# A change to a kernel

A Trainium2 kernel in raw Bass. Each change is traced through the code before it is run; then its result is given, and at the end why.

## The inputs

The reference program's inputs, by name, type and shape:

~~~text
x: float32 [64, 64, 256]
ctx_512: float32 [64, 64, 64]
L0_attn_Wq: float32 [256, 2048]
L0_attn_Wk: float32 [256, 2048]
L0_attn_Wv: float32 [256, 4096]
L0_attn_Wo: float32 [4096, 256]
L0_attn_Wa: float32 [256, 16]
L0_attn_Wb: float32 [256, 16]
L0_attn_qcw: float32 [2048, 4]
L0_attn_qcb: float32 [2048]
L0_attn_kcw: float32 [2048, 4]
L0_attn_kcb: float32 [2048]
L0_attn_vcw: float32 [4096, 4]
L0_attn_vcb: float32 [4096]
L0_ffn_w1: float32 [1024, 256]
L0_ffn_b1: float32 [1024]
L0_ffn_w2: float32 [256, 1024]
L0_ffn_b2: float32 [256]
~~~

## The kernel

This version passes the check below. Parts that the changes do not touch are left out, as marked.

~~~python
from contextlib import ExitStack
import numpy as np
import concourse.bass as bass
from concourse import mybir
ALU = mybir.AluOpType
ACT = mybir.ActivationFunctionType
F32 = mybir.dt.float32
F16 = mybir.dt.float16
AX_X = mybir.AxisListType.X
ds = bass.ds
P = 128
T = 64
E = 256
NB = 64
GT = 512
G = NB * T // GT
NP = GT // P
NH = 16
DK = 128
CD = 64
F = 1024
FB = F // P
WS = 64.0
D8 = 8
BL = 32
AHEAD = 4
NHEADS = G * NH
# ... lines 28 to 33 left out
C_REP = 384
C_GM = C_REP + 256
# ... lines 36 to 50 left out
def build(nc, x, ctxT, ctxR, wall, wo, wab, cw, w1, b1, w2, b2, cst, out):
    ctx = ExitStack()
    with ctx:
        def sb(name, shape, dt=F32):
            return ctx.enter_context(nc.sbuf_tensor(name, shape, dt))
        def sem(name):
            return ctx.enter_context(nc.semaphore(name))
        WH = sb("WH", [P, 2, NH * 512], F16)
        WL = sb("WL", [P, 2, NH * 512], F16)
        WO = sb("WO", [P, 2 * NH, E])
        SCR = sb("SCR", [P, 8192])
        CST = sb("CST", [P, NCST])
        CW = sb("CW", [P, NH, 20])
        AB32 = sb("AB32", [P, 2, 32])
        ABH = sb("ABH", [P, 2, 32], F16)
        ABL = sb("ABL", [P, 2, 32], F16)
        W1 = sb("W1", [P, 2, F], F16)
        W2 = sb("W2", [P, FB, E], F16)
        B1 = sb("B1", [P, FB])
        B2 = sb("B2", [P, E])
        XP = sb("XP", [P, 2, NP, E])
        XN = sb("XN", [P, 2, NP, E])
# ... lines 73 to 82 stand in the diff
        Y = sb("Y", [P, 4, GT])
        KQ = sb("KQ", [P, 2, 2, GT])
        SQ = sb("SQ", [P, GT])
        NEG = sb("NEG", [P, NP, BL])
        U0S = sb("U0S", [P, NP, T])
        M = sb("M", [P, 2, NP, T])
        KN = sb("KN", [P, 2, BL])
# ... lines 90 to 92 left out
        RI = sb("RI", [P, BL])
        KNL = sb("KNL", [P, BL])
# ... lines 95 to 101 stand in the diff
        NBAT = G * 2
        XHD = dram("XHD", [G, P, 4, GT], F16)
        EQD = dram("EQD", [G, P, NH, 256])
        BED = dram("BED", [P, G * 64])
# ... lines 106 to 109 left out
        QND = dram("QND", [NBAT, P, BL])
        X1D = dram("X1D", [G, P, NP, E])
        def scr(lo, n):
            return SCR[:, lo:lo + n]
        V = XN[:, 0].rearrange("p a e -> p (a e)").rearrange("p (b t) -> p b t", t=GT)
        VW = XN[:, 1]
        ZG = XV[:, :, :].rearrange("p c t -> p (c t)").bitcast(F32).rearrange("p (n h) -> p n h", h=32)
        XKF = XK[:, :, :].rearrange("p c t -> p (c t)").bitcast(F32)
# ... lines 118 to 125 stand in the diff
        TERN = Y[:, :, :].rearrange("p b t -> p (b t)")
        GEX = Y[:, 0:2, :].rearrange("p k (n h) -> p k n h", h=NH)
        LTA = Y[:, 2, :].rearrange("p (n h) -> p n h", h=NH)
        LTM = Y[:, 3, :].rearrange("p (n h) -> p n h", h=NH)
        LP = scr(0, 1024).rearrange("p (j i) -> p j i", j=BL)
        LPD = scr(0, 1024 + BL + 1)[:, 0:BL * (BL + 1)].rearrange("p (j i) -> p j i", j=BL)[:, :, 0]
        LY = scr(1024, 1024).rearrange("p (j i) -> p j i", j=BL)
        LYD = scr(1024, 1024 + BL + 1)[:, 0:BL * (BL + 1)].rearrange("p (j i) -> p j i", j=BL)[:, :, 0]
        LT_ = scr(2048, 1024)
        PGK = [scr(3072 + 512 * i, 512) for i in range(2)]
        PGV = [scr(4096 + 512 * i, 512).rearrange("p (a k t) -> p a k t", a=NP, k=2) for i in range(2)]
        PGVF = [scr(4096 + 512 * i, 512) for i in range(2)]
        EN = [scr(5120 + 512 * i, 512).rearrange("p (l t) -> p l t", t=T) for i in range(2)]
# ... lines 139 to 152 stand in the diff
        BANK = [ctx.enter_context(nc.psum_tensor(f"PS{i}", [P, GT], F32)) for i in range(8)]
        PJ = BANK[0:4]
        CH, VWB = BANK[4], BANK[5]
        AC = BANK[6:8]
        psN = CH[:, 0:128].rearrange("p (a t) -> p a t", a=NP)
# ... lines 158 to 175 stand in the diff
        LW = [S[f"ld_w{n}"] for n in range(4)]
        def start_counts(eng, who):
            for n in owned[who].split():
                eng.sem_inc(S[n], 1)
        def at(count):
            return count + 1
# ... lines 182 to 184 left out
        def pairs(h, per=1, more=0):
# ... lines 186 to 215 left out
        def _(sp):
# ... lines 217 to 392 left out
                if ph == 2 and exists(back(k, 8)):
                    load_query_sums(back(k, 8))
# ... lines 395 to 445 stand in the diff
                for p in range(NP):
                    for n in range(2):
                        pool.wait_ge(S["dec_exp"], at(8 * g + 2 * p + n + 1))
                        eq = EQB[g % 2][:, 8 * n:8 * n + 8, p, :]
                        nc.gpsimd.tensor_tensor(eq, eq, CST[:, C_MQ:C_MQ + 64][:, None, :].broadcast_to([P, 8, T]), ALU.mult).then_inc(S["masked"], 1)
            def lanes_begin(k):
                def done(n):
                    pool.wait_ge(S["lane"], batches(k, LANE_OPS, n))
                pool.wait_ge(S["ld_lp"], batches(k, 64, 64))
                pool.wait_ge(S["ld_bl"], batches(k, 64, 64))
                pool.nop(nofuse=True)
                nc.gpsimd.tensor_scalar(KD[:, :], LPD, 1e-24, None, ALU.max).then_inc(S["lane"], 1)
# ... lines 458 to 460 left out
                nc.gpsimd.tensor_tensor(RI[:, :], KD[:, :], MHALF[:, :], ALU.pow).then_inc(S["lane"], 1)
# ... lines 462 to 465 left out
                nc.gpsimd.tensor_tensor(KNL[:, :], KD[:, :], RI[:, :], ALU.mult).then_inc(S["lane"], 1)
                done(5)
                nc.gpsimd.tensor_tensor(RI[:, :], RI[:, :], RI[:, :], ALU.mult).then_inc(S["lane"], 1)
                done(6)
                nc.gpsimd.tensor_tensor(RI[:, :], RI[:, :], BLN[:, :], ALU.mult).then_inc(S["lane"], 1)
                done(7)
                nc.gpsimd.tensor_tensor(LP, LP, RI[:, :][:, :, None].broadcast_to([P, BL, BL]), ALU.mult).then_inc(S["lane"], 1)
# ... lines 473 to 479 left out
                nc.gpsimd.tensor_tensor(LY[:, j + 1:BL, 0:m], LY[:, j + 1:BL, 0:m], t, ALU.subtract).then_inc(S["lane"], 1)
            def lanes_end(k):
                pool.wait_ge(S["lane"], batches(k, LANE_OPS, LANE_OPS - 3))
                nc.gpsimd.tensor_tensor(LY, LY, RI[:, :][:, :, None].broadcast_to([P, BL, BL]), ALU.mult).then_inc(S["lane"], 1)
                pool.wait_ge(S["ld_ql"], batches(k, 16, 16))
                pool.nop(nofuse=True)
                nc.gpsimd.tensor_scalar(QL[:, :], QL[:, :], 1e-24, None, ALU.max).then_inc(S["lane"], 1)
                pool.wait_ge(S["lane"], batches(k, LANE_OPS, LANE_OPS - 1))
                nc.gpsimd.tensor_tensor(QNL[:, :], QL[:, :], MHALF[:, :], ALU.pow).then_inc(S["lane"], 1)
            def squares(k):
                pool.wait_ge(S["silu2"], heads(k, 1, 1))
                pool.wait_ge(S["qs_mm"], heads(k))
                nc.gpsimd.tensor_tensor(SQ[:, :], KQ[:, k[1] % 2, 1, :], KQ[:, k[1] % 2, 1, :], ALU.mult).then_inc(S["sq"], 1)
            def step(v, k):
# ... lines 494 to 500 left out
                    if ph == 7:
                        lanes_end(kb)
# ... lines 503 to 521 stand in the diff
            A_ = nc.scalar
            def split(n):
                act.wait_ge(LW[n % 4], 16 * (n // 4 + 1))
                A_.activation(WH[:, n // 4, (n % 4) * 2048:(n % 4 + 1) * 2048], SCR[:, (n % 4) * 2048:(n % 4 + 1) * 2048],
                              ACT.Copy, scale=WS).then_inc(S["w_hi"], 1)
# ... lines 527 to 588 left out
            def step(v, k):
# ... lines 590 to 609 left out
                if exists(v):
                    silu_v(v, 1)
# ... lines 612 to 637 stand in the diff
            V_ = nc.vector
            dve.wait_ge(S["ld_const"], 80)
            V_.tensor_copy(ABH[:, :, :], AB32[:, :, :]).then_inc(S["conv_scaled"], 1)
            cwv = CW[:, :, :].rearrange("p h (b n) -> p (h b) n", n=5)[:, :, 0:4]
            V_.tensor_scalar(cwv, cwv, 1.0 / WS, None, ALU.mult).then_inc(S["conv_scaled"], 1)
            dve.wait_ge(S["conv_scaled"], 2)
            V_.tensor_tensor(ABL[:, :, :], AB32[:, :, :], ABH[:, :, :], ALU.subtract).then_inc(S["conv_scaled"], 1)
            V_.memset(XB[:, :, :, GT:GT + 1], 0.0).then_inc(S["conv_scaled"], 1)
# ... lines 646 to 662 stand in the diff
                    dve.wait_ge(S["xh_done"], at(2 * g + c + 1))
                    V_.tensor_tensor(XB[:, s, 2 + c, 0:GT], PJ[2 * s + c][:, :], XB[:, s, c, 0:GT], ALU.subtract).then_inc(S["xl_done"], 1)
            def gates_in(g):
                dve.wait_ge(S["gate_mm"], at(g + 1))
                V_.tensor_copy(ZG[:, NP * g:NP * g + NP, :], BANK[4 + g % 2][:, 0:128].rearrange("p (a n) -> p a n", a=NP)).then_inc(S["z_done"], 1)
            for g in range(G):
                s = g % 2
                dve.wait_ge(S[f"ld_x{s}"], at(16 * (g // 2) + 16))
                pair_stats("ln_step", 13 * g, XP[:, s])
                norm_stats("ln_step", 13 * g)
# ... lines 673 to 749 left out
                V_.tensor_tensor(M[:, v[1] % 2], psU, T1[u][:, l0:l0 + 4, :], ALU.mult).then_inc(S["m_done"], 1)
# ... lines 751 to 757 left out
            def residual(g):
                dve.wait_ge(S["out_mm"], at(g * NH + NH))
                dve.wait_ge(S["ld_xa"], at(g * 16 + 16))
                for n in range(2):
                    xv = XP[:, 0, 2 * n:2 * n + 2, :].rearrange("p a e -> p (a e)")
                    V_.tensor_tensor(xv, AC[n][:, :], xv, ALU.add).then_inc(S["xa_done"], 1)
            def step(v, k):
# ... lines 765 to 778 left out
                if exists(k):
                    for m in (1, 2, 3):
# ... lines 781 to 853 stand in the diff
            mm = nc.tensor.matmul
            pe.wait_ge(S["ld_const"], 80)
            pe.wait_ge(S["conv_scaled"], 4)
            def transposes(g):
# ... lines 858 to 861 left out
                for c in range(2):
                    for p in range(NP):
                        ins = nc.tensor.transpose(PJ[2 * s + c][:, P * p:P * p + P], XN[:, s, p, P * c:P * c + P], ident)
                    ins.then_inc(S["tr_done"], 1)
            def gates(g):
# ... lines 867 to 870 left out
                for p in range(NP):
                    for n in range(2):
                        k = 0
                        for c in range(2):
                            for xi, wt in ((c, ABH), (2 + c, ABH), (c, ABL)):
                                o = P * p + 1 - n
                                ins = mm(BANK[4 + s][:, 32 * p + 16 * n:32 * p + 16 * n + 16], XB[:, s, xi, o:o + P], wt[:, c, 16 * n:16 * n + 16],
# ... lines 878 to 885 left out
            for g in range(G):
                for p in range(NP):
                    n0 = NP * g + p
                    pe.wait_ge(S["rhq_done"], at(n0 + 1))
                    if n0 >= 2:
                        pe.wait_ge(S["dec_exp"], at(2 * n0 - 2))
                    for n in range(2):
                        mm(PJ[2 * (p % 2) + n][:, :], CST[:, C_LE:C_LE + 128], RHQ[p % 2][:, 8 * n:8 * n + 8, :].rearrange("p a t -> p (a t)"),
# ... lines 894 to 900 stand in the diff
                pe.wait_ge(S[f"conv{b}"], heads(h, 3))
                n = 0
                w0 = (h[1] % NH) * 512 + WCOL[b]
                for c in range(2):
                    for wt, xi in ((WH, c), (WH, 2 + c), (WL, c)):
                        ins = mm(PJ[b][:, :], wt[:, c, w0:w0 + P], xb[:, xi, :], start=(n == 0), stop=(n == 5))
                        n += 1
                ins.then_inc(S[f"proj{b}"], 1)
            def values(w, half):
                if half == 0:
                    pe.wait_ge(S["silu0"], heads(w, 1, 1))
                    pe.wait_ge(S["silu1"], heads(w, 1, 1))
                pe.wait_ge(S["vw_ev"], heads(w, 2, half))
                for i in range(2):
                    a = 2 * half + i
                    for n in range(2):
                        ins = mm(VWB[:, E * i:E * i + E], V[:, n, P * a:P * a + P], WO[:, 2 * (w[1] % NH) + n, :], start=(n == 0), stop=(n == 1))
# ... lines 918 to 923 left out
            def off_diagonal(v):
# ... lines 925 to 928 left out
                for a in range(NP):
                    for n in range(2):
                        r = 64 * n
                        ins = mm(psN[r + 32:r + 64, a, :], PGV[s][r:r + 32, a, 0, 32:64], EN[u][r:r + 32, l0 + a, 0:32],
# ... lines 933 to 1012 left out
            pe.wait_ge(S["conv0"], at(3 * NHEADS))
            pe.wait_ge(S["conv1"], at(3 * NHEADS))
            pe.wait_ge(S["conv2"], at(3 * NHEADS))
            pe.wait_ge(S["conv3"], at(3 * NHEADS))
# ... lines 1017 to 1097 stand in the diff
    import concourse.bacc as _bacc
# ... lines 1099 to 1101 left out
    x = a["x"].reshape(G, NP, P, E).transpose(0, 2, 1, 3)
    c = a["ctx_512"]
    ctxT = c.reshape(G, 8 * T, CD).transpose(0, 2, 1)
    ctxR = c.reshape(G, 8, T, CD).transpose(0, 2, 1, 3)
    wq = a["L0_attn_Wq"].reshape(E, NH, DK)
    wk = a["L0_attn_Wk"].reshape(E, NH, DK)
    wv = a["L0_attn_Wv"].reshape(E, NH, 2 * DK)
# ... lines 1109 to 1118 left out
    b2 = _np.broadcast_to(a["L0_ffn_b2"][None, :], (P, E))
# ... lines 1120 to 1131 left out
~~~

## The check

Each version is built for the chip and then run in the instruction-level simulator with its race detector on. The run must end, and the outputs must be finite and agree with the reference within bounds. A version can fail by a data race, a semaphore race, a deadlock, NaN or inf, wrong values, a read of memory that it has not written, or a refusal by the build. The simulator fills memory that was never written with NaN and refuses most reads of bytes that still belong to an earlier tile.

## Change 1, to the kernel above

~~~diff
--- before.py
+++ after.py
@@ -73,10 +73,10 @@
         XB = sb("XB", [P, 2, 4, GT + 1], F16)
         XV = sb("XV", [P, 4, GT], F16)
         XK = sb("XK", [P, 4, GT], F16)
-        STT6 = sb("STT6", [P, NP, 6])
-        MV = sb("MV", [P, NP, 2])
-        RSTD = sb("RSTD", [P, NP])
-        VE = sb("VE", [P, NP])
+        STT6 = sb("STT6", [P, 2, NP, 6])
+        MV = sb("MV", [P, 2, NP, 2])
+        RSTD = sb("RSTD", [P, 2, NP])
+        VE = sb("VE", [P, 2, NP])
         MHALF = sb("MHALF", [P, BL])
         PHALF = sb("PHALF", [P, BL])
         MONE = sb("MONE", [P, BL])
@@ -95,7 +95,7 @@
         QNL = sb("QNL", [P, BL])
         ONES = sb("ONES", [P, BL])
         VB = sb("VB", [P, 64, 2, 9])
-        MX = sb("MX", [P, 4, 8])
+        MX = sb("MX", [P, 2, 8])
         SMALL = sb("SMALL", [P, 8])
         def dram(name, shape, dt=F32):
             return nc.dram_tensor(name, shape, dt).ap()
@@ -118,8 +118,6 @@
         LA = XKF[:, 0:512].rearrange("p (n h) -> p n h", h=NH)
         BEA = XKF[:, 512:1024].rearrange("p (g h a) -> p g h a", g=G, a=NP)
         XVF = XV[:, :, :].rearrange("p c t -> p (c t)").bitcast(F32)
-        CT = XVF[0:CD, 0:512]
-        VT = XVF[:, 512:1024].rearrange("p (b c) -> p b c", c=CD)
         WRAW = [KQ[:, :, :, :].rearrange("p s k t -> p (s k t)"), XP[:, :, :, :].rearrange("p s a e -> p (s a e)")]
         EQB = [scr(4096 * i, 4096).rearrange("p (h a t) -> p h a t", h=NH, a=NP) for i in range(2)]
         RHQ = [V.rearrange("p a (h t) -> p (a h) t", t=T), VW.rearrange("p a (h t) -> p (a h) t", t=T)]
@@ -139,14 +137,18 @@
         T1 = [scr(6144 + 512 * i, 512).rearrange("p (l t) -> p l t", t=T) for i in range(2)]
         EQM = [scr(7168 + 256 * i, 256) for i in range(2)]
         QS = [scr(7680 + 128 * i, 128) for i in range(2)]
-        KG = scr(0, 4096).rearrange("p (c b g t) -> p c b g t", c=2, b=8, g=4)
-        ES = scr(4096, 2048).rearrange("p (c r g t) -> p c r g t", c=2, r=4, g=4)
-        PT = scr(6144, 2048).rearrange("p (r q s) -> p r q s", r=4, q=4)
-        H = scr(0, 4096).rearrange("p (f t) -> p f t", f=FB)
-        HH = scr(4096, 2048).bitcast(F16).rearrange("p (f t) -> p f t", f=FB)
-        HL = scr(6144, 2048).bitcast(F16).rearrange("p (f t) -> p f t", f=FB)
-        QT = KQ[:, 0]
-        XF = [XB[:, 0, 2 * i:2 * i + 2, 0:GT] for i in range(2)]
+        WHF, WLF = [w[:, :, :].rearrange("p c n -> p (c n)").bitcast(F32) for w in (WH, WL)]
+        WOF = WO[:, :, :].rearrange("p n e -> p (n e)")
+        KG = [f.rearrange("p (c b g t) -> p c b g t", c=2, b=8, g=4) for f in (scr(0, 4096), WLF[:, 0:4096])]
+        ES = [WLF[:, 4096 + 512 * n:4608 + 512 * n] for n in range(8)]
+        PT = [WHF[:, 512 * n:512 * n + 512].rearrange("p (q s) -> p q s", q=4) for n in range(8)]
+        HH = WHF[:, 4096:6144].bitcast(F16).rearrange("p (f t) -> p f t", f=FB)
+        HL = WHF[:, 6144:8192].bitcast(F16).rearrange("p (f t) -> p f t", f=FB)
+        H = WOF[:, 0:4096].rearrange("p (f t) -> p f t", f=FB)
+        XC = [WOF[:, 4096 + 1024 * n:5120 + 1024 * n].rearrange("p (a e) -> p a e", e=E) for n in range(3)]
+        VBS = [VB, scr(4096, 1152).rearrange("p (n g d) -> p n g d", g=2, d=9)]
+        VTS = [XVF[:, 512 * n:512 * n + 512].rearrange("p (b c) -> p b c", c=CD) for n in range(2)]
+        QT = [KQ[:, n] for n in range(2)]
         RS = U0S[:, 0, 0:32]
         OB = M[:, 0].rearrange("p a t -> p (a t)").rearrange("p (n d) -> p n d", d=D8)
         ident = CST[:, C_ID:C_ID + 128]
@@ -158,18 +160,17 @@
         psU = CH[:, 128:384].rearrange("p (a t) -> p a t", a=NP)
         psQ = CH[:, 384:512]
         gram = CH[:, :].rearrange("p (a k t) -> p a k t", a=NP, k=2)
-        PT2 = BANK[0:2]
-        SCB = BANK[2:6]
+        SCB, TRB, PVB = BANK[0:2], BANK[2:4], BANK[4:6]
         names = "ld_const ld_wo ld_w0 ld_w1 ld_w2 ld_w3 ld_tern w_split w_hi tern_sum tern_all tern_done zeroed conv_scaled".split()
         owned = {
             "sync": """ld_x0 ld_x1 st_xh0 st_xh1 st_eq0 st_eq1 st_be ld_xv ld_xk ld_eq0 ld_eq1 ld_pv0 ld_pv1 ld_en0 ld_en1 ld_t0 ld_t1
-                       ld_kn0 ld_kn1 st_pg0 st_pg1 st_qs0 st_qs1 ld_lp ld_bl ld_ql st_le ld_xa st_x1 ld_y0 ld_y1 ld_ctx st_out0 st_out1""",
-            "pool": "rstd masked sq lane vb_done rstd2",
-            "act": """xh_done gate_s dec_exp tap0 tap1 tap2 tap3 silu0 silu1 silu2 silu3 vw_ev n_ev qs_ev xh2 exp_done pt_done gelu_done""",
+                       ld_kn0 ld_kn1 st_pg0 st_pg1 st_qs0 st_qs1 ld_lp ld_bl ld_ql st_le ld_xa st_x1 ld_y0 ld_y1 ld_y2 ld_kg0 ld_kg1 ld_vt0 ld_vt1 st_out0 st_out1 st_out2""",
+            "pool": "rstd masked sq lane kg_zero vb_done rstd_a rstd_b hh_done b2_done",
+            "act": """xh_done gate_s dec_exp tap0 tap1 tap2 tap3 silu0 silu1 silu2 silu3 vw_ev n_ev qs_ev qt_done xh2 exp_done pt_done gelu_done""",
             "dve": """ln_step xl_done z_done gate_v rhq_done conv0 conv1 conv2 conv3 m_done pg_done xa_done
-                      ln2 xl2 kg_done mx_done sub_done rs_done ob_done nrm_done hh_done hl_done b2_done x3_done zero_e""",
+                      ln_a ln_b xl2 mx_done sub_done rs_done ob_done nrm_done hl_done x3_done zero_e""",
             "pe": """tr_done gate_mm dec_mm proj0 proj1 proj2 proj3 vw_mm nu_mm qs_mm h_mm out_mm gr_mm
-                     tr2 rep_mm sc_mm pt_mm pv_mm f1_mm f2_mm""",
+                     tr_a tr_b sc_mm pt_mm pv_mm f1_mm f2_mm""",
         }
         names += " ".join(owned.values()).split()
         S = {n: sem(n) for n in names}
@@ -395,51 +396,60 @@
             schedule(sp, step)
             keep(G - 1)
             sp.wait_ge(S["st_x1"], at(16 * G))
-            def group(g, g2, par):
-                one = ds(g, 1)
-                sp.wait_ge(S[f"st_out{par}"], at(g2 * 16))
-                sp.nop(nofuse=True)
-                sp.dma_start(XP[:, par], X1D[one].rearrange("a p n e -> (a p) n e")).then_inc(S[f"ld_y{par}"], 16)
-                sp.wait_ge(S["kg_done"], at(g * 2))
-                sp.wait_ge(S["vb_done"], at(g * 2))
-                sp.nop(nofuse=True)
-                sp.dma_start(CT, ctxT[one].rearrange("a c t -> (a c) t")).then_inc(S["ld_ctx"], 16)
-                sp.dma_start(VT[0:64], ctxR[one].rearrange("a t b c -> (a t) b c")).then_inc(S["ld_ctx"], 16)
-                sp.dma_start(VT[64:128], ctxR[one].rearrange("a t b c -> (a t) b c")).then_inc(S["ld_ctx"], 16)
-            def result(g, par):
-                sp.wait_ge(S["x3_done"], at(g * 2 + 2))
-                sp.nop(nofuse=True)
-                sp.dma_start(out[ds(g, 1)].rearrange("a p n e -> (a p) n e"), XP[:, par]).then_inc(S[f"st_out{par}"], 16)
-            group(0, 0, 0)
-            with sp.Fori(0, G // 2 - 1) as g2:
-                group(g2 * 2 + 1, g2, 1)
-                result(g2 * 2, 0)
-                group(g2 * 2 + 2, g2 + 1, 0)
-                result(g2 * 2 + 1, 1)
-            group(G - 1, G // 2 - 1, 1)
-            result(G - 2, 0)
-            result(G - 1, 1)
-            for par in range(2):
-                sp.wait_ge(S[f"st_out{par}"], at(8 * G))
+            def keys(i):
+                s = i % 2
+                if i < 2:
+                    sp.wait_ge(S["kg_zero"], at(i + 1))
+                else:
+                    sp.wait_ge(S["sc_mm"], at(8 * (i - 1)))
+                for c in range(2):
+                    for r in range(4):
+                        for q in range(4):
+                            row = 32 * r + D8 * q
+                            kv = 4 * c + r
+                            sp.dma_start(KG[s][row:row + D8, c, :, q, :],
+                                         ctxT[i, D8 * kv:D8 * kv + D8, :].rearrange("d (b t) -> d b t", t=T)).then_inc(S[f"ld_kg{s}"], 16)
+            def attended(i):
+                s = i % 2
+                if i >= 2:
+                    sp.wait_ge(S["vb_done"], at(2 * i - 2))
+                for n in range(2):
+                    sp.dma_start(VTS[s][64 * n:64 * n + 64], ctxR[i]).then_inc(S[f"ld_vt{s}"], 16)
+            def rows(i):
+                s = i % 3
+                sp.wait_ge(S[f"st_out{s}"], at(16 * (i // 3)))
+                sp.dma_start(XC[s], X1D[i]).then_inc(S[f"ld_y{s}"], 16)
+            def result(i):
+                s = i % 3
+                sp.wait_ge(S["x3_done"], at(2 * i + 2))
+                sp.dma_start(out[i], XC[s]).then_inc(S[f"st_out{s}"], 16)
+            rows(0)
+            keys(0)
+            attended(0)
+            rows(1)
+            keys(1)
+            attended(1)
+            rows(2)
+            for i in range(G):
+                if i + 2 < G:
+                    keys(i + 2)
+                    attended(i + 2)
+                result(i)
+                if i + 3 < G:
+                    rows(i + 3)
+            for s in range(3):
+                sp.wait_ge(S[f"st_out{s}"], at(16 * ((G - s + 2) // 3)))
         @block.gpsimd
         def _(pool):
             start_counts(pool, "pool")
-            nc.gpsimd.memset(VB[:, :, :, :], 0.0).then_inc(S["zeroed"], 1)
+            nc.gpsimd.memset(MHALF[:, :], -0.5).then_inc(S["zeroed"], 1)
             pool.wait_ge(S["zeroed"], 1)
-            nc.gpsimd.memset(VB[:, :, :, 8:9], 0.0).then_inc(S["zeroed"], 1)
+            nc.gpsimd.memset(ONES[:, :], 1.0).then_inc(S["zeroed"], 1)
             pool.wait_ge(S["zeroed"], 2)
-            nc.gpsimd.memset(VB[0:64, :, 0, 8:9], 1.0).then_inc(S["zeroed"], 1)
-            pool.wait_ge(S["zeroed"], 3)
-            nc.gpsimd.memset(VB[64:128, :, 1, 8:9], 1.0).then_inc(S["zeroed"], 1)
-            pool.wait_ge(S["zeroed"], 4)
-            nc.gpsimd.memset(MHALF[:, :], -0.5).then_inc(S["zeroed"], 1)
-            pool.wait_ge(S["zeroed"], 5)
-            nc.gpsimd.memset(ONES[:, :], 1.0).then_inc(S["zeroed"], 1)
-            pool.wait_ge(S["zeroed"], 6)
             pool.wait_ge(S["ld_const"], 80)
             for g in range(G):
                 pool.wait_ge(S["ln_step"], at(g * 13 + 9))
-                nc.gpsimd.tensor_tensor(RSTD[:, :], VE[:, :], MHALF[:, 0:NP], ALU.pow).then_inc(S["rstd"], 1)
+                nc.gpsimd.tensor_tensor(RSTD[:, 0], VE[:, 0], MHALF[:, 0:NP], ALU.pow).then_inc(S["rstd"], 1)
             pool.wait_ge(S["tern_sum"], 2)
             nc.gpsimd.partition_all_reduce(SMALL[:, 2:4], SMALL[:, 0:2], P, bass.bass_isa.ReduceOp.add).then_inc(S["tern_all"], 1)
             for g in range(G):
@@ -503,19 +513,58 @@
                 if exists(back(k, 1)):
                     squares(back(k, 1))
             schedule(pool, step)
-            with pool.Fori(0, G) as g:
-                pool.wait_ge(S["ld_ctx"], at(g * 48 + 48))
-                pool.wait_ge(S["pv_mm"], at(g * 4))
-                pool.nop(nofuse=True)
+            for s in range(2):
+                pool.wait_ge(S[f"st_pg{s}"], at(16 * (NHEADS // 2)))
+            pool.wait_ge(S["st_le"], at(48 * 2 * G))
+            nc.gpsimd.memset(scr(0, 4096), 0.0).then_inc(S["kg_zero"], 1)
+            for b in range(4):
+                pool.wait_ge(S[f"proj{b}"], at(NHEADS))
+            pool.wait_ge(S["kg_zero"], at(1))
+            nc.gpsimd.memset(WLF[:, 0:4096], 0.0).then_inc(S["kg_zero"], 1)
+            pool.wait_ge(S["kg_zero"], at(2))
+            pool.wait_ge(S["nu_mm"], at(NHEADS))
+            pool.wait_ge(S["m_done"], at(NHEADS))
+            for n in range(2):
+                v = VBS[n]
+                nc.gpsimd.memset(v[:, :, :, :], 0.0).then_inc(S["zeroed"], 1)
+                pool.wait_ge(S["zeroed"], 3 + 3 * n)
+                nc.gpsimd.memset(v[0:64, :, 0, 8:9], 1.0).then_inc(S["zeroed"], 1)
+                pool.wait_ge(S["zeroed"], 4 + 3 * n)
+                nc.gpsimd.memset(v[64:128, :, 1, 8:9], 1.0).then_inc(S["zeroed"], 1)
+                pool.wait_ge(S["zeroed"], 5 + 3 * n)
+            def value_blocks(i):
+                pool.wait_ge(S[f"ld_vt{i % 2}"], at(32 * (i // 2) + 32))
+                if i >= 2:
+                    pool.wait_ge(S["pv_mm"], at(4 * i - 4))
                 for n in range(2):
-                    pool.wait_ge(S["vb_done"], at(g * 2 + n))
-                    pool.nop(nofuse=True)
-                    nc.gpsimd.tensor_copy(VB[64 * n:64 * n + 64, :, n, 0:8],
-                                          VT[64 * n:64 * n + 64, :, :].rearrange("p b (k d) -> p (b k) d", d=D8)).then_inc(S["vb_done"], 1)
-                pool.wait_ge(S["vb_done"], at(g * 2 + 2))
+                    pool.wait_ge(S["vb_done"], at(2 * i + n))
+                    nc.gpsimd.tensor_copy(VBS[i % 2][64 * n:64 * n + 64, :, n, 0:8],
+                                          VTS[i % 2][64 * n:64 * n + 64].rearrange("p b (k d) -> p (b k) d", d=D8)).then_inc(S["vb_done"], 1)
+                pool.wait_ge(S["vb_done"], at(2 * i + 2))
+            def rstd(i, side, ln, done):
+                pool.wait_ge(S[ln], at(13 * i + 9))
+                nc.gpsimd.tensor_tensor(RSTD[:, side], VE[:, side], MHALF[:, 0:NP], ALU.pow).then_inc(S[done], 1)
+            def biased(i):
+                pool.wait_ge(S["ln_b"], at(13 * i + 13))
                 for n in range(2):
-                    pool.wait_ge(S["ln2"], at(g * 26 + 13 * n + 9))
-                    nc.gpsimd.tensor_tensor(RSTD[:, :], VE[:, :], MHALF[:, 0:NP], ALU.pow).then_inc(S["rstd2"], 1)
+                    xv = XC[i % 3][:, 2 * n:2 * n + 2, :]
+                    nc.gpsimd.tensor_tensor(xv, xv, B2[:, :][:, None, :].broadcast_to([P, 2, E]), ALU.add).then_inc(S["b2_done"], 1)
+            def high_parts(i):
+                for f in range(FB):
+                    pool.wait_ge(S["gelu_done"], at(FB * i + f + 1))
+                    if f == 0:
+                        pool.wait_ge(S["f2_mm"], at(FB * i))
+                    nc.gpsimd.tensor_copy(HH[:, f, :], H[:, f, :]).then_inc(S["hh_done"], 1)
+            rstd(0, 0, "ln_a", "rstd_a")
+            value_blocks(0)
+            for i in range(G + 1):
+                if i:
+                    rstd(i - 1, 1, "ln_b", "rstd_b")
+                    high_parts(i - 1)
+                    biased(i - 1)
+                if i + 1 < G:
+                    rstd(i + 1, 0, "ln_a", "rstd_a")
+                    value_blocks(i + 1)
         @block.scalar
         def _(act):
             start_counts(act, "act")
@@ -612,26 +661,46 @@
                 if exists(k):
                     tap(k, 3)
             schedule(act, step)
-            def transposed(g, n):
+            def queries(i):
                 for c in range(2):
-                    act.wait_ge(S["tr2"], at(g * 4 + 2 * n + c + 1))
-                    dst = QT[:, c, :] if n == 0 else XB[:, 0, c, 0:GT]
-                    A_.activation(dst, PT2[c][:, :], ACT.Copy).then_inc(S["xh2"], 1)
-            with act.Fori(0, G) as g:
-                transposed(g, 0)
-                for p in range(NP):
-                    pid = g * NP + p
-                    for r in range(4):
-                        act.wait_ge(S["sub_done"], at(pid * 4 + r + 1))
-                        A_.activation(ES[:, :, r], ES[:, :, r], ACT.Exp, scale=float(D8) ** -0.5).then_inc(S["exp_done"], 1)
-                    for r in range(4):
-                        act.wait_ge(S["pt_mm"], at(pid * 4 + r + 1))
-                        act.wait_ge(S["pv_mm"], at(pid))
-                        A_.activation(PT[:, r], PT2[r % 2][:, :].rearrange("p (q s) -> p q s", q=4), ACT.Copy).then_inc(S["pt_done"], 1)
-                transposed(g, 1)
+                    act.wait_ge(S["tr_a"], at(2 * i + c + 1))
+                    if i >= 2:
+                        act.wait_ge(S["sc_mm"], at(8 * i - 8))
+                    A_.activation(QT[i % 2][:, c, :], TRB[c][:, :], ACT.Copy).then_inc(S["qt_done"], 1)
+            def ffn_rows(i):
+                for c in range(2):
+                    act.wait_ge(S["tr_b"], at(2 * i + c + 1))
+                    act.wait_ge(S["f1_mm"], at(FB * i))
+                    A_.activation(XB[:, 0, c, 0:GT], TRB[c][:, :], ACT.Copy).then_inc(S["xh2"], 1)
+            def exponentials(i, u):
+                for j in range(2):
+                    n = 16 * i + 2 * u + j
+                    act.wait_ge(S["sub_done"], at(n + 1))
+                    A_.activation(ES[n % 8], ES[n % 8], ACT.Exp, scale=float(D8) ** -0.5).then_inc(S["exp_done"], 1)
+            def transposed(i, u):
+                for j in range(2):
+                    n = 16 * i + 2 * u + j
+                    act.wait_ge(S["pt_mm"], at(n + 1))
+                    act.wait_ge(S["pv_mm"], at(4 * i + u // 2 - 1))
+                    A_.activation(PT[n % 8], TRB[j][:, :].rearrange("p (q s) -> p q s", q=4), ACT.Copy).then_inc(S["pt_done"], 1)
+            def gelus(i):
                 for f in range(FB):
-                    act.wait_ge(S["f1_mm"], at(g * FB + f + 1))
-                    A_.activation(H[:, f, :], SCB[f % 4][:, :], ACT.Gelu, bias=B1[:, f:f + 1]).then_inc(S["gelu_done"], 1)
+                    act.wait_ge(S["f1_mm"], at(FB * i + f + 1))
+                    act.wait_ge(S["hl_done"], at(FB * (i - 1) + f + 1 if i else 0))
+                    A_.activation(H[:, f, :], TRB[f % 2][:, :], ACT.Gelu, bias=B1[:, f:f + 1]).then_inc(S["gelu_done"], 1)
+            queries(0)
+            for i in range(G):
+                for u in range(8):
+                    if u == 3 and i:
+                        gelus(i - 1)
+                    if u == 7 and i + 1 < G:
+                        queries(i + 1)
+                    exponentials(i, u)
+                    transposed(i, u)
+                    if u == 1 and i:
+                        ffn_rows(i - 1)
+            ffn_rows(G - 1)
+            gelus(G - 1)
         @block.vector
         def _(dve):
             start_counts(dve, "dve")
@@ -646,17 +715,17 @@
             def pair_stats(done, n0, src):
                 dve.wait_ge(S[done], at(n0))
                 for p in range(NP):
-                    V_.bn_stats(STT6[:, p, :], src[:, p, :]).then_inc(S[done], 1)
+                    V_.bn_stats(STT6[:, 0, p, :], src[:, p, :]).then_inc(S[done], 1)
             def norm_stats(done, n0):
                 dve.wait_ge(S[done], at(n0 + 4))
                 dve.nop(nofuse=True)
                 for p in range(NP):
-                    V_.bn_aggr(MV[:, p, :], STT6[:, p, :]).then_inc(S[done], 1)
+                    V_.bn_aggr(MV[:, 0, p, :], STT6[:, 0, p, :]).then_inc(S[done], 1)
                 dve.wait_ge(S[done], at(n0 + 8))
-                V_.tensor_scalar(VE[:, :], MV[:, :, 1], 1e-5, None, ALU.add).then_inc(S[done], 1)
+                V_.tensor_scalar(VE[:, 0], MV[:, 0, :, 1], 1e-5, None, ALU.add).then_inc(S[done], 1)
             def norm_apply(done, src, dst):
                 for p in range(NP):
-                    V_.tensor_scalar(dst[:, p, :], src[:, p, :], MV[:, p, 0:1], RSTD[:, p:p + 1], ALU.subtract, ALU.mult).then_inc(S[done], 1)
+                    V_.tensor_scalar(dst[:, p, :], src[:, p, :], MV[:, 0, p, 0:1], RSTD[:, 0, p:p + 1], ALU.subtract, ALU.mult).then_inc(S[done], 1)
             def low_parts(g):
                 s = g % 2
                 for c in range(2):
@@ -781,73 +850,94 @@
                         conv(k, 3, m)
             schedule(dve, step)
             residual(G - 1)
-            def group(g, g2, par):
-                XC = XP[:, par]
+            def sums(i, side, ln, pairs):
+                if pairs[0] == 0:
+                    dve.wait_ge(S[ln], at(13 * i))
+                for p in pairs:
+                    V_.bn_stats(STT6[:, side, p, :], XC[i % 3][:, p, :]).then_inc(S[ln], 1)
+            def moments(i, side, ln):
+                dve.wait_ge(S[ln], at(13 * i + 4))
+                for p in range(NP):
+                    V_.bn_aggr(MV[:, side, p, :], STT6[:, side, p, :]).then_inc(S[ln], 1)
+                dve.wait_ge(S[ln], at(13 * i + 8))
+                V_.tensor_scalar(VE[:, side], MV[:, side, :, 1], 1e-5, None, ALU.add).then_inc(S[ln], 1)
+            def normalized(i, side, ln, rstd, tr):
+                dve.wait_ge(S[rstd], at(i + 1))
+                dve.wait_ge(S[tr], at(2 * i))
+                for p in range(NP):
+                    V_.tensor_scalar(XN[:, side, p, :], XC[i % 3][:, p, :], MV[:, side, p, 0:1], RSTD[:, side, p:p + 1],
+                                     ALU.subtract, ALU.mult).then_inc(S[ln], 1)
+            def shifted_scores(i, u):
+                for j in range(2):
+                    n = 16 * i + 2 * u + j
+                    dve.wait_ge(S["sc_mm"], at(8 * i + u + 1))
+                    dve.wait_ge(S["sub_done"], at(n - 1) if n >= 2 else at(0))
+                    V_.tensor_reduce(MX[:, j, :], SCB[j][:, :].rearrange("p (n t) -> p n t", t=T), AX_X, ALU.max).then_inc(S["mx_done"], 1)
+                    dve.wait_ge(S["mx_done"], at(n + 1))
+                    if n >= 8:
+                        dve.wait_ge(S["pt_mm"], at(n - 7))
+                    V_.tensor_tensor(ES[n % 8].rearrange("p (n t) -> p n t", t=T), SCB[j][:, :].rearrange("p (n t) -> p n t", t=T),
+                                     MX[:, j, :][:, :, None].broadcast_to([P, 8, T]), ALU.subtract).then_inc(S["sub_done"], 1)
+            def attended(i, p):
+                n = 4 * i + p
+                pv = PVB[p % 2][:, 0:288].rearrange("p (n d) -> p n d", d=9)
+                dve.wait_ge(S["pv_mm"], at(n + 1))
+                dve.wait_ge(S["ob_done"], at(n))
+                V_.reciprocal(RS[:, :], pv[:, :, 8]).then_inc(S["rs_done"], 1)
+                dve.wait_ge(S["rs_done"], at(n + 1))
+                dve.wait_ge(S["nrm_done"], at(n))
+                V_.tensor_tensor(OB[:, :, :], pv[:, :, 0:8], RS[:, :][:, :, None].broadcast_to([P, 32, D8]), ALU.mult).then_inc(S["ob_done"], 1)
+                dve.wait_ge(S["ob_done"], at(n + 1))
+                V_.tensor_tensor(XC[i % 3][:, p, :], XC[i % 3][:, p, :], OB[:, :, :].rearrange("p n d -> p (n d)"), ALU.add).then_inc(S["nrm_done"], 1)
+                dve.wait_ge(S["nrm_done"], at(n + 1))
+                sums(i, 1, "ln_b", (p,))
+            def low_rows(i):
                 for c in range(2):
-                    dve.wait_ge(S["rep_mm"], at(g * 2 + c + 1))
-                    for b in range(8):
-                        ins = V_.tensor_tensor(KG[:, c, b], SCB[c][:, T * b:T * b + T][:, None, :].broadcast_to([P, 4, T]),
-                                               CST[:, C_GM:C_GM + 4][:, :, None].broadcast_to([P, 4, T]), ALU.mult)
-                    ins.then_inc(S["kg_done"], 1)
-                def layer_norm(n):
-                    n0 = g * 26 + 13 * n
-                    pair_stats("ln2", n0, XC)
-                    norm_stats("ln2", n0)
-                    dve.wait_ge(S["rstd2"], at(g * 2 + n + 1))
-                    dve.wait_ge(S["tr2"], at(g * 4 + 2 * n))
-                    norm_apply("ln2", XC, XN[:, 0])
-                dve.wait_ge(S[f"ld_y{par}"], at(g2 * 16 + 16))
-                layer_norm(0)
-                def softmax_in(p):
-                    pid = g * NP + p
-                    for r, src in enumerate(SCB):
-                        sv = src[:, :].rearrange("p (c g t) -> p c g t", c=2, g=4)
-                        dve.wait_ge(S["sc_mm"], at(pid + 1))
-                        dve.wait_ge(S["sub_done"], at(pid * 4 + r))
-                        V_.tensor_reduce(MX[:, r, :], src[:, :].rearrange("p (n t) -> p n t", t=T), AX_X, ALU.max).then_inc(S["mx_done"], 1)
-                        dve.wait_ge(S["mx_done"], at(pid * 4 + r + 1))
-                        if r == 0:
-                            dve.wait_ge(S["pt_mm"], at(pid * 4))
-                        V_.tensor_tensor(ES[:, :, r], sv, MX[:, r, :].rearrange("p (c g) -> p c g", c=2)[:, :, :, None].broadcast_to([P, 2, 4, T]),
-                                         ALU.subtract).then_inc(S["sub_done"], 1)
-                def softmax_out(p):
-                    pid = g * NP + p
-                    pv = AC[p % 2][:, 0:288].rearrange("p (n d) -> p n d", d=9)
-                    dve.wait_ge(S["pv_mm"], at(pid + 1))
-                    dve.wait_ge(S["ob_done"], at(pid))
-                    V_.reciprocal(RS[:, :], pv[:, :, 8]).then_inc(S["rs_done"], 1)
-                    dve.wait_ge(S["rs_done"], at(pid + 1))
-                    dve.wait_ge(S["nrm_done"], at(pid))
-                    V_.tensor_tensor(OB[:, :, :], pv[:, :, 0:8], RS[:, :][:, :, None].broadcast_to([P, 32, D8]), ALU.mult).then_inc(S["ob_done"], 1)
-                    dve.wait_ge(S["ob_done"], at(pid + 1))
-                    V_.tensor_tensor(XC[:, p, :], XC[:, p, :], OB[:, :, :].rearrange("p n d -> p (n d)"), ALU.add).then_inc(S["nrm_done"], 1)
-                for p in range(NP):
-                    softmax_in(p)
-                    if p:
-                        softmax_out(p - 1)
-                softmax_out(NP - 1)
-                dve.wait_ge(S["nrm_done"], at(g * NP + NP))
-                layer_norm(1)
-                for c in range(2):
-                    dve.wait_ge(S["xh2"], at(g * 4 + c + 3))
-                    V_.tensor_tensor(XB[:, 0, 2 + c, 0:GT], PT2[c][:, :], XB[:, 0, c, 0:GT], ALU.subtract).then_inc(S["xl2"], 1)
-                for f in range(FB):
-                    dve.wait_ge(S["gelu_done"], at(g * FB + f + 1))
-                    V_.tensor_copy(HH[:, f, :], H[:, f, :]).then_inc(S["hh_done"], 1)
-                    dve.wait_ge(S["hh_done"], at(g * FB + f + 1))
+                    dve.wait_ge(S["xh2"], at(2 * i + c + 1))
+                    dve.wait_ge(S["f1_mm"], at(FB * i))
+                    V_.tensor_tensor(XB[:, 0, 2 + c, 0:GT], TRB[c][:, :], XB[:, 0, c, 0:GT], ALU.subtract).then_inc(S["xl2"], 1)
+            def low_gelus(i, fs):
+                for f in fs:
+                    dve.wait_ge(S["hh_done"], at(FB * i + f + 1))
                     V_.tensor_tensor(HL[:, f, :], H[:, f, :], HH[:, f, :], ALU.subtract).then_inc(S["hl_done"], 1)
-                dve.wait_ge(S["ln2"], at(g * 26 + 26))
+            def results(i):
+                dve.wait_ge(S["f2_mm"], at(FB * i + FB))
                 for n in range(2):
-                    xv = XC[:, 2 * n:2 * n + 2, :]
-                    V_.tensor_tensor(xv, xv, B2[:, :][:, None, :].broadcast_to([P, 2, E]), ALU.add).then_inc(S["b2_done"], 1)
-                dve.wait_ge(S["f2_mm"], at(g + 1))
-                for n in range(2):
-                    xv = XC[:, 2 * n:2 * n + 2, :]
-                    dve.wait_ge(S["b2_done"], at(g * 2 + n + 1))
+                    xv = XC[i % 3][:, 2 * n:2 * n + 2, :]
+                    dve.wait_ge(S["b2_done"], at(2 * i + n + 1))
                     V_.tensor_tensor(xv, AC[n][:, :].rearrange("p (a e) -> p a e", a=2), xv, ALU.add).then_inc(S["x3_done"], 1)
-            with dve.Fori(0, G // 2) as g2:
-                for par in range(2):
-                    group(g2 * 2 + par, g2, par)
+            def arrived(i):
+                dve.wait_ge(S[f"ld_y{i % 3}"], at(16 * (i // 3) + 16))
+                sums(i, 0, "ln_a", range(NP))
+                moments(i, 0, "ln_a")
+            arrived(0)
+            normalized(0, 0, "ln_a", "rstd_a", "tr_a")
+            for i in range(G + 1):
+                live, last, following = i < G, i > 0, i + 1 < G
+                for u in range(8):
+                    if live:
+                        shifted_scores(i, u)
+                    if u == 0 and last:
+                        attended(i - 1, 3)
+                        moments(i - 1, 1, "ln_b")
+                    if u == 1 and last:
+                        normalized(i - 1, 1, "ln_b", "rstd_b", "tr_b")
+                    if u == 2 and last:
+                        low_rows(i - 1)
+                    if u in (2, 4, 6) and live:
+                        attended(i, u // 2 - 1)
+                    if u == 3 and last:
+                        low_gelus(i - 1, range(0, 3))
+                    if u == 4 and last:
+                        low_gelus(i - 1, range(3, 6))
+                    if u == 5 and following:
+                        arrived(i + 1)
+                    if u == 5 and last:
+                        low_gelus(i - 1, range(6, 8))
+                    if u == 6 and following:
+                        normalized(i + 1, 0, "ln_a", "rstd_a", "tr_a")
+                    if u == 7 and last:
+                        results(i - 1)
         @block.tensor
         def _(pe):
             start_counts(pe, "pe")
@@ -894,7 +984,7 @@
                            start=True, stop=True).then_inc(S["dec_mm"], 1)
             pe.wait_ge(S["w_split"], 8)
             pe.wait_ge(S["ld_wo"], 16)
-            pe.wait_ge(S["zeroed"], 6)
+            pe.wait_ge(S["zeroed"], 2)
             pe.wait_ge(S["dec_exp"], at(8 * G))
             def project(h, b, xb, loaded):
                 pe.wait_ge(S[loaded], groups(h, 16, 16))
@@ -1017,81 +1107,112 @@
             pe.wait_ge(S["m_done"], at(NHEADS))
             pe.wait_ge(S["xa_done"], at(2 * G))
             pe.wait_ge(S["tern_done"], 7)
-            def norm_transposes(g, n):
-                pe.wait_ge(S["ln2"], at(g * 26 + 13 * n + 13))
+            pe.wait_ge(S["vw_ev"], at(2 * NHEADS))
+            def rows_transposed(i, side, ln, done):
+                pe.wait_ge(S[ln], at(13 * i + 13))
                 for c in range(2):
                     for p in range(NP):
-                        ins = nc.tensor.transpose(PT2[c][:, P * p:P * p + P], XN[:, 0, p, P * c:P * c + P], ident)
-                    ins.then_inc(S["tr2"], 1)
-            with pe.Fori(0, G) as g:
-                pe.wait_ge(S["ld_ctx"], at(g * 48 + 48))
-                pe.wait_ge(S["gelu_done"], at(g * FB))
-                pe.wait_ge(S["hl_done"], at(g * FB))
+                        ins = nc.tensor.transpose(TRB[c][:, P * p:P * p + P], XN[:, side, p, P * c:P * c + P], ident)
+                    ins.then_inc(S[done], 1)
+            def scores(i, u):
+                p, h = u // 2, u % 2
+                pe.wait_ge(S["sub_done"], at(16 * i + 2 * u))
+                if u == 0:
+                    pe.wait_ge(S["qt_done"], at(2 * i + 2))
+                    pe.wait_ge(S[f"ld_kg{i % 2}"], at(512 * (i // 2) + 512))
                 for c in range(2):
-                    mm(SCB[c][:, :], CST[0:64, C_REP + 128 * c:C_REP + 128 * c + 128], CT, start=True, stop=True).then_inc(S["rep_mm"], 1)
-                norm_transposes(g, 0)
-                pe.wait_ge(S["xh2"], at(g * 4 + 2))
-                pe.wait_ge(S["kg_done"], at(g * 2 + 2))
-                pe.wait_ge(S["vb_done"], at(g * 2 + 2))
-                def scores(p):
-                    pid = g * NP + p
-                    if p:
-                        pe.wait_ge(S["sub_done"], at(pid * 4))
-                    for c in range(2):
-                        for n in range(2):
-                            b = 2 * p + n
-                            for r, dst in enumerate(SCB):
-                                ins = mm(dst[64 * n:64 * n + 64, 256 * c:256 * c + 256], QT[32 * r:32 * r + 32, c, T * b:T * b + T],
-                                         KG[32 * r:32 * r + 32, c, b].rearrange("p g t -> p (g t)"), start=True, stop=True, tile_position=(32 * r, 64 * n))
-                    ins.then_inc(S["sc_mm"], 1)
-                scores(0)
-                for p in range(NP):
-                    pid = g * NP + p
-                    for r in range(4):
-                        pe.wait_ge(S["exp_done"], at(pid * 4 + r + 1))
-                        if r >= 2:
-                            pe.wait_ge(S["pt_done"], at(pid * 4 + r - 1))
-                        else:
-                            pe.wait_ge(S["pt_done"], at(pid * 4))
-                        for q in range(4):
-                            ins = nc.tensor.transpose(PT2[r % 2][:, P * q:P * q + P], ES[:, q // 2, r, 2 * (q % 2):2 * (q % 2) + 2, :], ident)
-                        ins.then_inc(S["pt_mm"], 1)
-                    if p + 1 < NP:
-                        scores(p + 1)
-                    pe.wait_ge(S["pt_done"], at(pid * 4 + 4))
-                    if p >= 2:
-                        pe.wait_ge(S["nrm_done"], at(pid - 1))
-                    elif p == 0:
-                        pe.wait_ge(S["x3_done"], at(g * 2))
-                    for r in range(4):
-                        for q in range(4):
-                            kv = 4 * (q // 2) + r
-                            for n in range(2):
-                                b = 2 * p + n
-                                col = (2 * kv + q % 2) * 18
-                                ins = mm(AC[p % 2][64 * n:64 * n + 64, col:col + 18], PT[:, r, q, 64 * n:64 * n + 64],
-                                         VB[:, 8 * b + kv].rearrange("p g d -> p (g d)"), start=True, stop=True)
-                    ins.then_inc(S["pv_mm"], 1)
-                norm_transposes(g, 1)
-                pe.wait_ge(S["xl2"], at(g * 2 + 2))
-                pe.wait_ge(S["sub_done"], at(g * 16 + 16))
-                for f in range(FB):
-                    if f >= 4:
-                        pe.wait_ge(S["gelu_done"], at(g * FB + f - 3))
+                    for n in range(2):
+                        b = 2 * p + n
+                        for j in range(2):
+                            r = 2 * h + j
+                            ins = mm(SCB[j][64 * n:64 * n + 64, 256 * c:256 * c + 256], QT[i % 2][32 * r:32 * r + 32, c, T * b:T * b + T],
+                                     KG[i % 2][32 * r:32 * r + 32, c, b].rearrange("p g t -> p (g t)"), start=True, stop=True, tile_position=(32 * r, 64 * n))
+                ins.then_inc(S["sc_mm"], 1)
+            def transposes_of(i, u):
+                if u == 2 and i:
+                    pe.wait_ge(S["xl2"], at(2 * i))
+                if u == 3 and i:
+                    pe.wait_ge(S["gelu_done"], at(FB * i))
+                if u == 7 and i + 1 < G:
+                    pe.wait_ge(S["qt_done"], at(2 * i + 4))
+                for j in range(2):
+                    n = 16 * i + 2 * u + j
+                    pe.wait_ge(S["exp_done"], at(n + 1))
+                    if n >= 2:
+                        pe.wait_ge(S["pt_done"], at(n - 1))
+                    for q in range(4):
+                        ins = nc.tensor.transpose(TRB[j][:, P * q:P * q + P], ES[n % 8][:, P * q:P * q + P], ident)
+                    ins.then_inc(S["pt_mm"], 1)
+            def weighted(i, p):
+                n = 4 * i + p
+                pe.wait_ge(S["pt_done"], at(4 * n + 4))
+                if n >= 2:
+                    pe.wait_ge(S["ob_done"], at(n - 1))
+                if p == 0:
+                    pe.wait_ge(S["vb_done"], at(2 * i + 2))
+                for r in range(4):
+                    for q in range(4):
+                        kv = 4 * (q // 2) + r
+                        for b2 in range(2):
+                            col = (2 * kv + q % 2) * 18
+                            ins = mm(PVB[p % 2][64 * b2:64 * b2 + 64, col:col + 18], PT[(4 * n + r) % 8][:, q, 64 * b2:64 * b2 + 64],
+                                     VBS[i % 2][:, 8 * (2 * p + b2) + kv].rearrange("p g d -> p (g d)"), start=True, stop=True)
+                ins.then_inc(S["pv_mm"], 1)
+            def hidden(i, fs):
+                for f in fs:
+                    if f == 0:
+                        pe.wait_ge(S["xl2"], at(2 * i + 2))
+                    if f >= 2:
+                        pe.wait_ge(S["gelu_done"], at(FB * i + f - 1))
                     k = 0
                     for c in range(2):
                         for xi in (c, 2 + c):
-                            ins = mm(SCB[f % 4][:, :], W1[:, c, P * f:P * f + P], XB[:, 0, xi, 0:GT], start=(k == 0), stop=(k == 3))
+                            ins = mm(TRB[f % 2][:, :], W1[:, c, P * f:P * f + P], XB[:, 0, xi, 0:GT], start=(k == 0), stop=(k == 3))
                             k += 1
                     ins.then_inc(S["f1_mm"], 1)
-                pe.wait_ge(S["nrm_done"], at(g * NP + NP))
-                for f in range(FB):
-                    pe.wait_ge(S["hl_done"], at(g * FB + f + 1))
+            def summed(i, fs):
+                for f in fs:
+                    pe.wait_ge(S["hl_done"], at(FB * i + f + 1))
+                    if f == 0:
+                        pe.wait_ge(S["x3_done"], at(2 * i))
                     for p in range(NP):
                         for k, ht in enumerate((HH, HL)):
                             ins = mm(AC[p // 2][:, E * (p % 2):E * (p % 2) + E], ht[:, f, P * p:P * p + P], W2[:, f, :],
                                      start=(f == 0 and k == 0 and p % 2 == 0), stop=(f == FB - 1 and k == 1), skip_group_check=True)
-                ins.then_inc(S["f2_mm"], 1)
+                    ins.then_inc(S["f2_mm"], 1)
+            rows_transposed(0, 0, "ln_a", "tr_a")
+            scores(0, 0)
+            for i in range(G + 1):
+                live, last, following = i < G, i > 0, i + 1 < G
+                for u in range(8):
+                    if u == 0 and last:
+                        weighted(i - 1, 3)
+                    if u in (2, 4, 6) and live:
+                        weighted(i, u // 2 - 1)
+                    if u == 3 and last:
+                        if live:
+                            pe.wait_ge(S["pt_done"], at(16 * i + 6))
+                        hidden(i - 1, range(0, 4))
+                    if u == 7 and following:
+                        pe.wait_ge(S["pt_done"], at(16 * i + 14))
+                        rows_transposed(i + 1, 0, "ln_a", "tr_a")
+                    if u == 7 and last:
+                        summed(i - 1, range(5, 8))
+                    if u < 7 and live:
+                        scores(i, u + 1)
+                    if u == 7 and following:
+                        scores(i + 1, 0)
+                    if u == 3 and last:
+                        hidden(i - 1, range(4, 8))
+                    if live:
+                        transposes_of(i, u)
+                    if u == 1 and last:
+                        pe.wait_ge(S["pt_done"], at(16 * i + 4) if live else at(16 * i))
+                        rows_transposed(i - 1, 1, "ln_b", "tr_b")
+                    if u == 5 and last:
+                        summed(i - 1, range(0, 2))
+                    if u == 6 and last:
+                        summed(i - 1, range(2, 5))
 _NAMES = ["x", "ctxT", "ctxR", "wall", "wo", "wab", "cw", "w1", "b1", "w2", "b2", "cst"]
 def kernel(**inp):
     import numpy as _np
~~~

### Trace

1. Hunks in order.
- STT6, MV, RSTD and VE gain a side dimension; MX shrinks to 2 rows.
- CT and VT go.
- KG becomes a pair (SCR 0:4096 and WL). ES moves to WL. PT, HH and HL move to WH. H and XC (three) move to WO. VBS[1] moves to SCR 4096:5248, VTS and QT become pairs.
- Banks become SCB 0-1, TRB 2-3, PVB 4-5.
- Semaphores are renamed, and SP, Pool, ACT, DVE and PE get unrolled pipelines for G = 8.
- The early VB memsets move after phase 1, so `zeroed` is 2 there.

2. Shapes. WH and WL are 2*8192 fp16, so 8192 fp32 each. KG[1] is 0:4096, ES reaches 4096+8*512 = 8192. PT ends at 4096, HH at 6144, HL at 8192, each holding 4096 fp16 = 8*512. WO is 32*256 = 8192: H 0:4096, XC to 7168. VBS[1] is 64*2*9 = 1152. No overlaps. SBUF growth is 96+32+16+16-64 = 96 bytes; part of the total is left out.

3. Does anything overwrite WO while phase 1 reads it? `rows(0)` waits only `st_out0` at(0), but SP first passed `S["st_x1"], at(16 * G)`. That store follows `residual(G - 1)`, which waits `out_mm` at(128). The Trainium skill's TensorE page says matmuls complete in program order, so the `values` reads before that are finished. VTS over XV is covered alike.

4. KG[0] over SCR 0:4096 (LP, LY, LT_, PGK). Pool waits `st_pg0/1` and `st_le` at(768). The SP lines issuing those stores are left out; counts of 16 per head and 48 per batch fit the visible names. KG[1] waits `proj0..3` at(128), the last reads of WL. SP's `keys(0)` and `keys(1)` wait `kg_zero` 1 and 2, so no DMA meets the memset.

5. VBS[1] covers PGV and 128 columns of EN[0]. Is `nu_mm` at(128) enough if that semaphore counts more than once a head? `m_done` at(128) also stands before the memset, and needs psU of the last head. Memset counts: `zeroed` 2, then waits 3,4,5 and 6,7,8, matching one increment each. PE's `zeroed` wait of 2 matches the two that remain early.

6. Are the KG contents right? Row 32r+8q+d, block q, receives `ctxT` row 8*(4c+r)+d. Elsewhere the zero remains. `weighted` uses kv = 4*(q//2)+r, the same head map, and 128-column block q of ES is c = q//2, g = 2*(q%2). With u = 2p+h, r = 2h+j, n = 16i+4p+r, so `PT[(4 * n + r) % 8]` with n = 4i+p is the same slot.

7. Row tiles in a bank: the skill's PSUM page forbids two row tiles in one bank at once. In `scores(i,u)` bank j only sees r = 2h+j. The next unit changes r, but waits `sub_done` at(16i+2u): DVE has read both banks, so the earlier matmuls ended.

8. ES slot: DVE n=8 waits `pt_mm` at(1), the transpose of n=0. PT slot: `transposed(i,u)` waits `pv_mm` at(4i+u//2-1); for i=1,u=4 that is 5, pair 4, the slot's former reader. For i=0,u=0 it is at(-1)=0, met at once. MX[j] waits `sub_done` at(n-1), which covers n-2.

9. TRB is shared by three uses. Take i=1. u=1: after `transposes_of(1,1)`, `pt_done` at(20) = units 0 and 1, then the FFN transposes. u=2: `xl2` at(2) before TRB is reused, and xl2 follows xh2. u=3: `pt_done` at(22), then hidden; f=2 waits gelu 1 of its own group; `transposes_of(1,3)` waits `gelu_done` at(16-8)=at(8). u=7: `pt_done` at(30), query transposes, then `qt_done` at(6). Each reuse closes. At i=8, `pt_done` at(128) precedes the FFN transposes.

10. Could the queues wait on each other? Follow i=1.
- PE u=0 weighted(0,3) needs `pt_done` 16, from ACT's previous trip. scores(1,1) needs only shifted_scores(1,0).
- DVE u=1 normalized(0,1) needs Pool `rstd_b`; Pool reaches it after value_blocks(1), whose loads SP issued up front.
- PE u=3 issues hidden 0-3, then scores(1,4), which needs shifted_scores(1,3), placed before `low_gelus`. ACT runs all gelus before exponentials(1,3); PE hidden 4-7 come before transposes_of(1,3). No circle.
- u=5 arrived(2), u=6 normalized(2): Pool `rstd(2,0)` stands behind high_parts(0) and biased(0), whose gelus finished at u=3.
- ACT u=7 queries(2) before exponentials(1,7): PE's transposes wait `pt_done` 30, from ACT u=6. Then scores(2,0) needs shifted_scores(1,7), whose scores(1,7) PE issued at u=6.
- DVE u=7 results(0) need `f2_mm` 8, from summed(5..8), issued before scores(2,0).

11. SP: keys(i+2) waits `sc_mm` 8(i+1), then result(i) waits x3 2i+2 at the end of trip i+1. keys(3) thus goes out at the end of trip 1, needed at the end of trip 2; rows(3) likewise before arrived(3) in trip 2. At the tail st_out counts are 3,3,2 stores. No block.

12. Semaphore sharing by DMAs: the skill's DMA page warns of two DMAs filling one count. `ld_kg` waits for all 512 of a group, and the next group on that parity is issued only after `sc_mm`, behind PE's own wait. `ld_vt` sums 32, next after `vb_done`. `ld_y` has one load per slot outstanding.

13. FFN buffers. HL has no direct `f2_mm` wait: is summed(i-1) still reading it? `low_gelus` waits `hh_done`, and Pool's f=0 copy waited `f2_mm` at(8i). Closed. H waits `hl_done` of the same f one group before; XB waits `f1_mm` at(8i). XC: `biased` waits `ln_b` 13i+13, results wait `b2_done`.

14. PSUM groups: AC starts only on f=0,k=0,p even; the odd half finds cleared bits and overwrites, as the zero-region rule says. Banks 6-7 are used by nothing else here, and `x3_done` at(2i) guards restart. PVB waits `ob_done` at(n-1). Bank 5's first use is guarded by the added `vw_ev` at(256).

15. Operands: Pool's new copies and the bias add touch SBUF only (H, HH, XC, B2). Statistics: `sums` p=0 waits ln_b 13i, aggregation 13i+4, VE 13i+8, RSTD 13i+9; each side has its own rows. XN[:,1] is VW, whose reads `residual` has outlasted.

16. Weighing. The riskiest access is Pool's memset over SCR with counts whose producers are left out; `m_done` at(128), `st_le` at(768) and `proj` at(128) close it on what is printed. No failing place was found, so the forecast is a pass, with a residue for left-out uses of renamed buffers and for memory space.

Verdict before the run: it passes the check (chance of passing: 82 in 100).

### Result

The version passed the check. It also gave the right result on a Trainium2 chip.

## Why change 1 passed

A near version failed with a data race:

~~~text
RaceCondition: Single-core race (core 0)
READ(SCR) without proper synchronization with prior op WRITE(SCR) which is Pool instruction #1379, but this READ is only synchronized with Pool instructions through #1378. The current op is SDMA packets on HWDGE queue of SP (qSPDynamicHW) engines 0,1,2,3,4,5,6,7,8,9,10,11,12,13,14,15 (#1177 on engine 0).
Prior Instruction I-3700 :  PL Memset wait:S[st_pg1]>=1025 out=[dt.float32@SCR_set:[[8192, 128], [1, 4096]]] mode=Const constant=0  update:S[kg_zero]++1
[cut]
~~~

From that version to this one (the hunks that bear on the fault; 4 others are left out):

~~~diff
--- before.py
+++ after.py
@@ -514,5 +514,7 @@
                     squares(back(k, 1))
             schedule(pool, step)
-            pool.wait_ge(S["st_pg1"], at(16 * (NHEADS // 2)))
+            for s in range(2):
+                pool.wait_ge(S[f"st_pg{s}"], at(16 * (NHEADS // 2)))
+            pool.wait_ge(S["st_le"], at(48 * 2 * G))
             nc.gpsimd.memset(scr(0, 4096), 0.0).then_inc(S["kg_zero"], 1)
             for b in range(4):
~~~

The riskiest place is the first Pool write after phase 1, `memset(scr(0, 4096), 0.0)`. Those columns hold `LP`, `LY`, `LT_` and both `PGK` buffers, some still being stored by SP DMAs. Before it, the passing version waits for `st_pg0` and `st_pg1` at `at(16 * (NHEADS // 2))`, 1025 each, and for `st_le` at `at(48 * 2 * G)`, 769. KG's loads then follow `kg_zero`.

The near version waited only for `S[st_pg1]>=1025`, as its message prints. It names an SP-queue DMA that reads SCR, ordered with Pool only through #1378, against Memset #1379. So a store was still unordered with the memset. The message is cut before it names the read. Likely it is an `st_le` store, since its ordering reaches Pool, which writes the lane results.

The rule is in the message: two accesses to the same bytes, at least one of them a write, need an order. The DMA page says that completion is not FIFO per issuing engine and that the full semaphore count means that the data landed; here `st_pg1` cannot stand for the last `st_le` store, which SP issues later. The near version on a chip: not run. The 4 other hunks in which it differs are not printed.

The trace in hindsight. Step 4 decided it: it named the memset over `LP`, `LY`, `LT_` and `PGK` and closed it with `st_pg0/1` and `st_le` at(768). The near version's race lies at exactly the waits it lacked, and step 16 ranked that memset as riskiest.

Step 16 is wrong on one point: in Pool's code the `proj` and `m_done` waits stand after `memset(scr(0, 4096), 0.0)` and guard the later memsets of `WLF` and `VBS`, so they do not close that memset; `st_pg0`, `st_pg1` and `st_le` do, as step 4 says. 

Step 4 rested on left-out lines: the SP instructions that issue these stores are not printed, so their counts were taken from names. The pass settles that the waits can be met and suffice for the checker, and that the unprinted SBUF total fits; the run on the chip gave the right result.

To carry over. When a change makes an engine overwrite a scratch region that DMAs still read, list every store sourced from those columns and check that the first write is ordered after each one's completion, for example by a wait for its own full semaphore count, since one store's completion need not show another's.
